# A change to a kernel

A Trainium2 kernel in raw Bass. Each change is traced through the code before it is run; then its result is given, and at the end why.

## The inputs

From the reference program:

~~~python
kernel_name = 'mk_xattn_ffn_d1_seqx_r8_e2d1ea'
~~~

The reference program's inputs, by name, type and shape:

~~~text
x: float32 [4, 256, 128]
ctx_768: float32 [4, 1601, 96]
L0_xattn_Wq: float32 [128, 512]
L0_xattn_Wk: float32 [96, 512]
L0_xattn_Wv: float32 [96, 512]
L0_xattn_Wo: float32 [512, 128]
L0_xattn_bo: float32 [128]
L0_ffn_router_w: float32 [128, 8]
L0_ffn_router_b: float32 [8]
L0_ffn_sw1: float32 [128, 256]
L0_ffn_sb1: float32 [256]
L0_ffn_sw2: float32 [256, 128]
L0_ffn_sb2: float32 [128]
L0_ffn_rw1: float32 [8, 128, 256]
L0_ffn_rb1: float32 [8, 256]
L0_ffn_rw2: float32 [8, 256, 128]
L0_ffn_rb2: float32 [8, 128]
~~~

## The kernel

This version passes the check below. Parts that the changes do not touch are left out, as marked.

~~~python
from contextlib import ExitStack
import concourse.bass as bass
from concourse import mybir
P = 128
WARM = 21
REST_1 = 3
TOP = 2
LAG = 3
SLOTS = 7
ALU = mybir.AluOpType
ACT = mybir.ActivationFunctionType
F32 = mybir.dt.float32
F32R = mybir.dt.float32r
AX = mybir.AxisListType
LN_EPS = 1e-5
def key_units(chunks):
    return [list(range(c, min(c + 2, chunks))) for c in range(0, chunks, 2)]
def plan(batches, pairs, chunks, heads_per_pair, tiles, blocks, halves, experts):
    n_units = len(key_units(chunks))
    order = [(b, p) for b in range(batches) for p in range(pairs)]
    n_order = len(order)
    maxima = [[("ring", ("max", b, p, i, t, k)) for k in range(blocks) for t in range(tiles)
               for i in range(heads_per_pair)] for b, p in order]
    couples = [maxima[0][i:i + heads_per_pair] for i in range(0, len(maxima[0]), heads_per_pair)]
    def keys(n):
        if n >= n_order:
            return []
        b, p = order[n]
        return [("ring", ("k", b, p, 0)), ("ring", ("q", b, p))] + [("ring", ("k", b, p, k)) for k in range(1, blocks)]
    first, second = keys(0), keys(1)
    v0 = [("v0", c) for c in range(chunks)]
    pieces = [sum(couples[i:i + 2], []) for i in range(0, len(couples), 2)]
    out = first[:2] + [("wv", 0)] + first[2:3] + [("ctx0", 3)] + pieces[0] + first[3:4] + v0[:2] + pieces[1]
    out += first[4:] + v0[2:4] + [("m", 0)] + pieces[2] + v0[4:6] + pieces[3]
    out += [("shift", order[0])] + [("stats", t) for t in range(1, batches)]
    rest = v0[6:]
    out += rest[:2]
    for i, x in enumerate(second):
        out += [x] + rest[2 + i:3 + i]
    out += rest[2 + len(second):]
    for n, (b, p) in enumerate(order):
        ahead = maxima[n + 1] if n + 1 < n_order else []
        out += ahead[:3]
        for u in range(n_units):
            out.append(("scores", (b, p, u)))
            out += ahead[2 * u + 3:2 * u + 5]
            if n == n_order - 1 and u == 1:
                out.append(("spread", order[n - 1]))
            if u == 2 and p == 2 and b:
                out.append(("norm", b - 1))
        if ahead:
            out.append(("shift", order[n + 1]))
        vs = [("ring", ("v", b, c)) for c in range(chunks)] if p == 0 and b else []
        projections = keys(n + 2)
        if 0 < n < n_order - 1:
            out.append(("spread", order[n - 1]))
        if vs:
            for i, x in enumerate(projections or vs[:1]):
                out += ([x] if projections else []) + vs[2 * i:2 * i + 2]
            out += vs[2 * len(projections or vs[:1]):]
        else:
            out += projections
        if n == 0:
            out += [("normal", t) for t in range(1, batches)]
        if n == 1:
            out += [("ring", ("xn", 0)), ("ring", ("xn", 1))]
        if b and p == 1:
            out += [("ring", ("y", b - 1)), ("roots", b - 1)]
        if p == 1 and b + 1 < batches:
            out += [("ctx", (b + 1, k)) for k in range(blocks)]
        half, full = b * halves // batches - 1, b and b % (batches // halves) == 0
        if b:
            out += [("ring", ("xt", b - 1))] * (p == 2)
            if full and p == 3:
                out += [("ring", ("router", half)), ("exp", half)]
            if b - 1 and (b - 1) % (batches // halves) == 0:
                out += [("rank", half)] * (p == 0) + [("ring", ("wrow", half))] * (p == 2)
        if n == n_order - 2:
            out += [("w2", e) for e in range(experts)]
        out += [("w1", k) for k, at in enumerate((0, 2, 3)) if n == at]
        out.append(("add", (b, p)))
        out += [("values", (b, p, u, j)) for u, unit in enumerate(key_units(chunks)) for j in range(len(unit))]
        out.append(("sums", (b, p)))
        if n == n_order - 2:
            out += [("w2_low", e) for e in range(experts)]
    return out
def expert_order(half, experts):
    return [experts] + list(range(experts)) if half == 0 else list(range(experts)) + [experts]
def plan_experts(experts, chunks, halves, last_pair):
    b = last_pair[0]
    last = halves - 1
    per = (experts + 1) * chunks
    parts = [(None,)] * last + [(0, 1)]
    amid = {0: [("spread", last_pair)], 1: [("ring", ("y", b))],
            6: [("ring", ("router", last)), ("exp", last)]}
    behind = {2: [("roots", b)], 3: [("norm", b)], 6: [("rank", last)], 7: [("ring", ("wrow", last))]}
    out, n, waiting, weighted = [], 0, [], []
    for h in range(halves):
        for turn, e in enumerate(expert_order(h, experts)):
            new = list(range(n, n + chunks))
            out += [("first", i) for i in new]
            if (h, turn) == (0, 5):
                out.append(("ring", ("xt", b)))
            out += [("weigh", i) for i in new if e < experts]
            if h == 0:
                out += amid.get(turn, [])
            out += [("split", i) for i in weighted]
            weighted = new
            waiting.append(new)
            if len(waiting) > LAG:
                out += [("second", (i, part)) for i in waiting.pop(0) for part in parts[i // per]]
            if h and turn == LAG - 1:
                out.append(("out", (h - 1, None)))
            if h and turn == LAG:
                out.append(("ring", ("back", h - 1, None)))
# ... lines 116 to 126 left out
def build(nc, x, ctxT, Wq, Wk, Wv, Wo, bo, router_w, router_b, sw1, sb1, sw2, sb2, rw1, rb1, rw2, rb2, out):
    B, S, D = x.shape
    C, L = ctxT.shape[1:]
    INNER = Wv.shape[1]
    E, _, H = rw1.shape
    DH = 64
    HEADS = INNER // DH
    PAIRS = HEADS // 2
    T = S // P
    NT = B * T
    FULL = L // P
    REST = L - FULL * P
    CH = FULL + 1
    UNITS = key_units(CH)
    NU = len(UNITS)
    BLOCKS = 4
    BW = -(-L // BLOCKS)
    BW += BW % 2
    SCALE = float(DH) ** -0.5
    NE = E + 1
    HK = H // P
    HALF = 512
    NHALF = B * S // HALF
    TH = HALF // P
    SPREAD_GROUPS = [[range(0, 4), range(4, E)]] + [[range(0, 1), range(1, 4), range(4, E)]] * (NHALF - 1)
    W1_PARTS = (slice(0, PAIRS - 1), slice(PAIRS - 1, PAIRS + 1), slice(PAIRS + 1, NE))
    WLO, W3, W4 = 32, 64, 96
    assert D == P and 2 * DH == P and 0 < REST <= W4
    steps = plan(B, PAIRS, CH, 2, T, BLOCKS, NHALF, NE) + plan_experts(E, HK, NHALF, (B - 1, PAIRS - 1))
    ring_list = [w for kind, w in steps if kind == "ring"]
    ring_no = {w: k for k, w in enumerate(ring_list)}
    sorts = [[w for w in ring_list if w[0] == name] for name in ("v", "back")]
    sorts.append([w for w in ring_list if w[0] not in ("v", "back")])
    nth = {w: k for some in sorts for k, w in enumerate(some)}
    O_BANK = 7
    kinds = [kind for kind, _ in steps]
    ring_banks, ring_last, held, early_last = [], [], {}, {}
    for n, (kind, w) in enumerate(steps):
        if kind == "ring":
            k = len(ring_banks)
            lowest = 2 if n < kinds.index("scores") else 4 if n < kinds.index("first") else 5
            if n > kinds.index("scores") and not early_last:
                early_last.update(held)
            if w[0] == "k" and n > kinds.index("scores"):
                last = (w[1] * PAIRS + w[2] - 1) * NU - 1
                ring_banks.append(2 * ((last - (w[3] < 2)) % 2) + w[3] % 2)
                ring_last.append(None)
                continue
            bank = min(range(lowest, O_BANK), key=lambda i: held.get(i, -1))
            ring_banks.append(bank)
            ring_last.append(held.get(bank))
            held[bank] = k
    LAST_OF_4 = max(k for k, bank in enumerate(ring_banks) if bank == 4)
    hi_no = {w: i for i, w in enumerate(w for w in ring_list if w[0] in ("k", "q"))}
    def quarter(i):
        return slice(i * BW, min((i + 1) * BW, L))
    def unit_no(b, p, u):
        return (b * PAIRS + p) * NU + u
    with ExitStack() as ctx:
        def sb(name, shape, dt=F32):
            return ctx.enter_context(nc.sbuf_tensor(name, shape, dt))
        def sem(name):
            return ctx.enter_context(nc.semaphore(name))
        ident = sb("ident", [P, P])
        x_sb = sb("x_sb", [P, NT, D])
        x1 = x_sb
        xn = sb("xn", [P, NT, D])
        stats = sb("stats", [P, NT, 6])
# ... lines 195 to 207 left out
        KQ = 2 * L + 4 * S
# ... lines 209 to 213 left out
        wv_hi = sb("wv_hi", [C, INNER], F32R)
        wv_lo = sb("wv_lo", [C, INNER], F32R)
        w_all = sb("w_all", [P, 2, 2, INNER], F32R)
        (wq_hi, wq_lo), (wk_hi, wk_lo) = ((w_all[0:rows, 0, i], w_all[0:rows, 1, i]) for i, rows in ((0, D), (1, C)))
        ones_r = sb("ones_r", [P, P], F32R)
        shift_rows = sb("shift_rows", [P, 2, S], F32R)
        wo_sb = sb("wo_sb", [P, PAIRS, D])
        maxes = sb("maxes", [P, 2, 2 * T, BLOCKS])
        neg_row = sb("neg_row", [P, 2, 2 * T], F32R)
        probs = sb("probs", [P, SLOTS, 2, 2 * S])
        wv_sb = probs[0:C, SLOTS - 1, 0, :]
        work = sb("work", [P, 2, 2 * PAIRS * S])
        psum_keys = work[:, 0, :].rearrange("p (a b c) -> p a b c", a=2, b=2)
        ones = sb("ones", [P, DH])
        rden = sb("rden", [P, 2, T])
        inverse = sb("inverse", [P, S])
        repeated = sb("repeated", [P, T, 2, DH])
        oT = work[:, 1, :].rearrange("p (a b c) -> p a b c", a=2, b=PAIRS)
        bo_sb = sb("bo_sb", [P, D])
        bias_rows = sb("bias_rows", [NE * HK, P])
        biasT = sb("biasT", [P, NE * HK])
        turned = sb("turned", [P, 1])
        w1_sb = work[:].rearrange("p a b -> p (a b)")[:, 4 * PAIRS * S - NE * H:].rearrange("p (e h) -> p e h", e=NE)
        w1_hi = sb("w1_hi", [D, NE, H], F32R)
        w1_lo = sb("w1_lo", [D, NE, H], F32R)
        w2_hi = sb("w2_hi", [P, NE, HK, D], F32R)
        w2_sb = raw[:].rearrange("p (e k d) -> p e k d", e=NE, k=HK)
        rw_sb = sb("rw_sb", [D, E])
        rw_hi = sb("rw_hi", [D, E], F32R)
        rw_lo = sb("rw_lo", [D, E], F32R)
        rb_sb = sb("rb_sb", [P, E])
# ... lines 245 to 260 left out
        HID = (B * PAIRS * NU - NU) % SLOTS
        hid = probs[:, HID:HID + 2].rearrange("p a b c -> p (a b) c")
        HIDW = (HID + 2) % SLOTS
        hid_w = probs[:, HIDW:HIDW + 4].rearrange("p a b c -> p (a b) c")
        SPLITS = KQ // HALF
        hid_hi, hid_lo = (t[:, 0:SPLITS * HALF].rearrange("p (n c) -> p n c", c=HALF) for t in (kq_hi, kq_lo))
        def w2_lo(e):
            per = L // (HK * D)
            t = (ctxT_hi_all, ctxT_lo_all)[e // per]
            return t[:, B % 2, e % per * HK * D:(e % per + 1) * HK * D].rearrange("p (k d) -> p k d", k=HK)
        ps = ctx.enter_context(nc.psum_tensor("ps", [P, 8, 512], F32))
        def score_banks(n):
            return ps[:, 2 * (n % 2):2 * (n % 2) + 2, :]
        def ring(k):
            return ps[:, ring_banks[k], :]
        lexp_bank, chosen_bank = (ps[:, O_BANK, i * TH * E:(i + 1) * TH * E].rearrange("p (t e) -> p t e", e=E)
                                  for i in range(2))
        def routing(w):
            return (lexp_bank, chosen_bank) if w == NHALF - 1 else (lexp[:], chosen[:])
        o_bank = ps[:, O_BANK, 0:S]
        sums_bank = ps[:, O_BANK, S:2 * S]
        HID_BANKS = (0, 1, 2, 4)
        HB = len(HID_BANKS)
        def hid_bank(n):
            return ps[:, HID_BANKS[n % HB], :]
        def spread_weights(h, e):
            if h == 0 and e < 4:
                return raw[:, e * HALF:(e + 1) * HALF]
            return v_sb[:, 4 + e if h else e - 4, :]
        def spread_group(h, e):
            return [group for group in SPREAD_GROUPS[h] if e in group][0]
        def out_bank(h, part):
            return ps[:, 3, :] if part is None else ps[:, (O_BANK, 3)[part], 0:S]
        def tokens(h, part):
            return slice(h * HALF, (h + 1) * HALF) if part is None else slice(h * HALF + part * S, h * HALF + part * S + S)
        ctx_hi_ready, ctx_lo_ready = sem("ctx_hi_ready"), sem("ctx_lo_ready")
        wv_hi_ready, w2_hi_ready = sem("wv_hi_ready"), sem("w2_hi_ready")
        kq_hi_ready, rden_ready = sem("kq_hi_ready"), sem("rden_ready")
        wrow_zero = sem("wrow_zero")
        v_taken = sem("v_taken")
        s_ctx0, s_wqk1 = [sem(f"loaded_ctx0_{i}") for i in range(BLOCKS)], sem("loaded_wqk1")
        s_wqk, s_x0, s_x, s_wv = sem("loaded_wqk"), sem("loaded_x0"), sem("loaded_x"), sem("loaded_wv")
        s_ctx = [sem(f"loaded_ctx{b}") for b in range(B)]
        s_wo, s_bias, s_w1, s_w2 = sem("loaded_wo"), sem("loaded_bias"), sem("loaded_w1"), sem("loaded_w2")
        s_shift = [sem(f"shifted_{pair}") for pair in range(B * PAIRS)]
        s_rw, s_b2, s_bo = sem("loaded_router"), sem("loaded_b2"), sem("loaded_bo")
        bo_added, b2_split = sem("bo_added"), sem("b2_split")
        pool_done = sem("pool_done")
        consts_ready = sem("consts_ready")
        w_split, w1_split = sem("w_split"), sem("w1_split")
        rstd_ready = sem("rstd_ready")
        var_ready = sem("var_ready")
        dve_done = sem("dve_done")
        setup_filled = sem("setup_filled")
        setup_taken = sem("setup_taken")
        xn0_ready, xn_ready = sem("xn0_ready"), sem("xn_ready")
        s_bias_turned = sem("bias_turned")
        ring_filled = sem("ring_filled")
        ring_taken = sem("ring_taken")
        sums_filled, sums_taken = sem("sums_filled"), sem("sums_taken")
        spread_filled, inverse_ready = sem("spread_filled"), sem("inverse_ready")
        repeated_ready = sem("repeated_ready")
        max_ready = sem("max_ready")
        scores_ready = sem("scores_ready")
        probs_ready = sem("probs_ready")
        values_done = sem("values_done")
        summed = sem("summed")
        v0_filled, v0_taken = sem("v0_filled"), sem("v0_taken")
        first_ready = sem("first_ready")
        w0_hi_ready, w0_ready, wq0_ready = sem("w0_hi_ready"), sem("w0_ready"), sem("wq0_ready")
        w_rest_hi_ready, w_rest_ready = sem("w_rest_hi_ready"), sem("w_rest_ready")
        logit_ready, lexp_ready, w_ready = sem("logit_ready"), sem("lexp_ready"), sem("w_ready")
        h_ready, hid_ready, hidw_ready = sem("h_ready"), sem("hid_ready"), sem("hidw_ready")
        hid_hi_ready, hid_lo_ready = sem("hid_hi_ready"), sem("hid_lo_ready")
        w2_split = sem("w2_split")
        w_rows_ready, s_rows = sem("w_rows_ready"), [sem(f"kept_rows_{h}") for h in range(NHALF)]
        rows_dram = nc.dram_tensor("weight_rows", (NHALF, E, HALF), F32, kind="Internal").ap()
# ... lines 338 to 341 left out
        def sums_done(b, p):
            return sums_taken, b * PAIRS + p + 1
        def taken(w):
            if w[0] == "v":
                return v_taken, nth[w] + 1
            if w[0] == "back":
                return out_ready, nth[w] + 1
            return ring_taken, nth[w] + 1
        def twice(rows):
            return rows.rearrange("p t (a r) -> p t a r", r=W3)
        def activations(n):
            return hid[:, n % 4, :] if items[n][1] == E else hid_w[:, n % 8, :]
        def key_parts(w):
            pair, k = w[1] * PAIRS + w[2], ring_no[w]
            if w[0] == "q":
                return q_hi[:, pair % 4, :], q_lo[:, pair % 4, :], ring(k)[:, 0:S]
            cs = quarter(w[3])
            first = cs.start - min(cs.start, L - BW)
            return k_hi[:, pair % 2, cs], k_lo[:, pair % 2, cs], ring(k)[:, first:first + cs.stop - cs.start]
        block = ctx.enter_context(nc.Block())
        items = [(h, e, k) for h in range(NHALF) for e in expert_order(h, E) for k in range(HK)]
        NI = len(items)
        LAST_LO = NI - 2 * HK
# ... lines 365 to 368 left out
        LAST_UNIT = B * PAIRS * NU
        LAST_PAIR = (B - 1, PAIRS - 1)
        HID_UNITS = LAST_UNIT - NU + 2
        HID_SUMS = (B * PAIRS - 1) * (NU - 1) + HID_UNITS - (LAST_UNIT - NU) - 1
        assert HID + 2 <= SLOTS and HIDW + 4 <= SLOTS and (HID_UNITS - 1) % SLOTS == HID + 1
        def adds(pair, u):
            return "dve" if u >= NU - 2 or pair == B * PAIRS - 1 else "pool"
# ... lines 376 to 395 left out
        def _(sp):
            xv = x_sb[:].rearrange("p (b j) d -> p b (j d)", j=T)
            xd = x.rearrange("b (p j) d -> p b (j d)", j=T)
            def spread_rows(h, i):
                group = SPREAD_GROUPS[h][i]
                for e in group:
                    sp.dma_start(spread_weights(h, e), rows_dram[h][e:e + 1, :].to_broadcast([P, HALF])
                                 ).then_inc(s_spread[h, group], 16)
            def keep_rows(h):
                sp.wait_ge(w_rows_ready, h + 1)
                sp.dma_start(rows_dram[h], w_rows).then_inc(s_rows[h], 16)
                sp.wait_ge(s_rows[h], 16)
            def load_ctx(b):
                if b:
                    sp.wait_ge(ctx_lo_ready, BLOCKS * b)
                for i in range(1 if b else BLOCKS):
                    cs = slice(0, L) if b else quarter(i)
                    sp.dma_start(ctx_raw[:, cs], ctxT[b][:, cs]).then_inc(s_ctx[b] if b else s_ctx0[i], 16)
            sp.dma_start(xv[:, 0:1], xd[:, 0:1]).then_inc(s_x0, 16)
            sp.dma_start(wk_sb[:, 0:P], Wk[:, 0:P]).then_inc(s_wqk, 16)
# ... lines 416 to 437 left out
            for kind, w in steps:
# ... lines 439 to 454 left out
                if kind == "scores" and w == (B - 2, 2, 0):
                    sp.wait_ge(ctx_lo_ready, BLOCKS * B)
                    sp.dma_start(w2_sb[:, 0:E], rw2.rearrange("e (k p) d -> p e k d", p=P)).then_inc(s_w2, 16)
                    sp.dma_start(w2_sb[:, E], sw2.rearrange("(k p) d -> p k d", p=P)).then_inc(s_w2, 16)
# ... lines 459 to 479 left out
        def _(pool):
            g = nc.gpsimd
            done = [0]
            def own(ins):
                done[0] += 1
                ins.then_inc(pool_done, 1)
            def then_own(ins):
                own(ins)
                pool.wait_ge(pool_done, done[0])
            def inverse_roots(tiles, round_no):
                pool.wait_ge(var_ready, round_no)
                if round_no == 1:
                    g.tensor_tensor(rstd[:, tiles], veps[:, tiles], neg_half[:, tiles], ALU.pow).then_inc(rstd_ready, 1)
                    return
                then_own(g.tensor_scalar(veps[:, tiles], mv[:, tiles, 1], LN_EPS, None, ALU.add))
                then_own(g.tensor_tensor(rstd[:, tiles], veps[:, tiles], neg_half[:, tiles], ALU.pow))
                then_own(g.tensor_tensor(shift[:, tiles], mv[:, tiles, 0], rstd[:, tiles], ALU.mult))
                g.tensor_scalar(shift[:, tiles], shift[:, tiles], -1.0, None, ALU.mult).then_inc(rstd_ready, 1)
            own(g.memset(ones[:], 1.0))
            own(g.memset(neg_half[:], -0.5))
# ... lines 500 to 506 left out
            def low_part(b, i):
                pool.wait_ge(ctx_hi_ready, BLOCKS * b + i + 1)
                cs = quarter(i)
                g.tensor_tensor(ctxT_lo[:, b % 2, cs], ctx_raw[:, cs], ctxT_hi[0:C, b % 2, cs].bitcast(F32),
                                ALU.subtract).then_inc(ctx_lo_ready, 1)
# ... lines 512 to 536 left out
            def added(b, p):
                pool.wait_ge(summed, (b * PAIRS + p + 1) * (NU - 1))
# ... lines 539 to 585 left out
        def _(act):
            def high_part(b, i):
                act.wait_ge(s_ctx[b] if b else s_ctx0[i], 16)
                if b >= 2:
                    act.wait_ge(scores_ready, unit_no(b - 1, 0, 0))
                cs = quarter(i)
                nc.scalar.copy(ctxT_hi[0:C, b % 2, cs], ctx_raw[:, cs]).then_inc(ctx_hi_ready, 1)
            def normal(src, tiles, round_no):
                act.wait_ge(rstd_ready, round_no)
                for t in tiles:
                    ins = nc.scalar.activation(xn[:, t, :], src[:, t, :], ACT.Identity, bias=shift[:, t:t + 1],
                                               scale=rstd[:, t:t + 1])
                ins.then_inc(xn_ready, 1)
            act.wait_ge(s_wqk, 32)
            nc.scalar.copy(wk_hi[:, 0:P], wk_sb[:, 0:P]).then_inc(w0_hi_ready, 1)
            nc.scalar.copy(wq_hi[:, 0:P], wq_sb[:, 0:P]).then_inc(w0_hi_ready, 1)
            for i in range(2):
                high_part(0, i)
            act.wait_ge(setup_filled, 1)
            nc.scalar.copy(xnT_hi[:, 0:S], ps[:, 7, 0:S]).then_inc(first_ready, 1)
            high_part(0, 2)
            for kind, w in steps:
                if kind == "m":
                    act.wait_ge(s_wqk1, 32)
                    nc.scalar.copy(wk_hi[:, P:INNER], wk_sb[:, P:INNER])
                    nc.scalar.copy(wq_hi[:, P:INNER], wq_sb[:, P:INNER]).then_inc(w_rest_hi_ready, 1)
                elif kind == "ctx0":
                    high_part(0, w)
                elif kind == "wv":
                    act.wait_ge(s_wv, 16)
                    nc.scalar.copy(wv_hi[:], wv_sb).then_inc(wv_hi_ready, 1)
                elif kind == "ring" and w[0] in ("k", "q"):
                    act.wait_ge(ring_filled, ring_no[w] + 1)
                    hi, _, src = key_parts(w)
                    nc.scalar.copy(hi, src).then_inc(kq_hi_ready, 1)
                elif kind == "ctx":
                    high_part(*w)
                elif kind == "sums":
                    pair = w[0] * PAIRS + w[1]
                    act.wait_ge(rden_ready, pair + 1)
                    if pair:
                        act.wait_ge(spread_filled, pair)
                    nc.scalar.copy(repeated[:], rden[:].rearrange("p h t -> p t h").unsqueeze(3)
                                   .to_broadcast([P, T, 2, DH])).then_inc(repeated_ready, 1)
                elif kind == "spread":
                    pair = w[0] * PAIRS + w[1]
                    act.wait_ge(spread_filled, pair + 1)
                    if pair:
                        act.wait_ge(sums_taken, pair)
                    nc.scalar.copy(inverse[:], sums_bank).then_inc(inverse_ready, 1)
                elif kind == "normal":
                    normal(x_sb, range(w * T, w * T + T), 2)
                elif kind == "norm":
                    if w == 0:
                        act.wait_ge(*taken(("xn", 1)))
                    normal(x1, range(w * T, (w + 1) * T), w + 3)
                elif kind == "ring" and w[0] == "v":
                    b, c = w[1:]
                    rows = P if c < FULL else REST
                    act.wait_ge(ring_filled, ring_no[w] + 1)
                    act.wait_ge(values_done, unit_no(b - 1, PAIRS - 1, c // 2) + 1)
                    nc.scalar.copy(v_sb[0:rows, c, :], ring(ring_no[w])[0:rows, :]).then_inc(v_taken, 1)
                elif kind == "w2":
                    if w == 0:
                        act.wait_ge(s_w2, 32)
                        act.wait_ge(scores_ready, unit_no(B - 1, 0, 0))
                    nc.scalar.copy(w2_hi[:, w], w2_sb[:, w]).then_inc(w2_hi_ready, 1)
                elif kind == "v0":
                    rows = P if w < FULL else REST
                    act.wait_ge(v0_filled, w + 1)
                    nc.scalar.copy(v_sb[0:rows, w, :], ps[0:rows, w % 2, :]).then_inc(v0_taken, 1)
                elif kind == "scores":
                    n, u = unit_no(*w), w[2]
                    act.wait_ge(scores_ready, n + 1)
                    if n == SLOTS - 1:
                        act.wait_ge(w_split, 1)
                    if n >= SLOTS:
                        act.wait_ge(values_done, n - SLOTS + 1)
                        pair, uu = (n - SLOTS) // NU, (n - SLOTS) % NU
                        act.wait_ge(summed, pair * (NU - 1) + max(uu, 1))
                    src, dst = score_banks(n), probs[:, n % SLOTS]
                    if u == NU - 1:
# ... lines 668 to 675 left out
                elif kind == "split":
# ... lines 677 to 681 left out
                    if items[n][1] == E:
                        act.wait_ge(hid_ready, n + 1)
                    else:
                        act.wait_ge(hidw_ready, weighed[n])
                    nc.scalar.copy(hid_hi[:, n % SPLITS, :], activations(n)).then_inc(hid_hi_ready, 1)
                elif kind == "first":
                    n, e, k = w, items[w][1], items[w][2]
# ... lines 689 to 693 left out
                    c = e * HK + k
                    nc.scalar.activation(hid[:, n % 4, :] if e == E else hid_bank(n), hid_bank(n), ACT.Gelu,
                                         bias=biasT[:, c:c + 1]).then_inc(hid_ready, 1)
        @block.vector
        def _(dve):
            v = nc.vector
            count = [0]
            def then_own(ins):
                count[0] += 1
                ins.then_inc(dve_done, 1)
                dve.wait_ge(dve_done, count[0])
            def halves(hi, lo, src, signal):
                then_own(v.tensor_copy(hi, src))
                v.tensor_tensor(lo, src, hi.bitcast(F32), ALU.subtract).then_inc(signal, 1)
            def moments(src, tiles):
                for t in tiles:
                    ins = v.bn_stats(stats[:, t, :], src[:, t, :])
                then_own(ins)
                for t in tiles:
                    ins = v.bn_aggr(mv[:, t, :], stats[:, t, :])
                return ins
            def quotient(b, p):
                pair = b * PAIRS + p
                dve.wait_ge(inverse_ready, pair + 1)
                if (b, p) in ((0, 0), (0, 2), (1, 0)):
                    dve.wait_ge(w1_split, ((0, 0), (0, 2), (1, 0)).index((b, p)) + 1)
                v.tensor_tensor(oT[:, b % 2, p, :], o_bank, inverse[:], ALU.mult).then_inc(sums_taken, 1)
            def mark_best(w):
                dve.wait_ge(logit_ready, w + 1)
                for t in range(TH):
                    ins = v.max(top8[:, t, :], logit[:, t, 0:E])
                then_own(ins)
                then_own(v.memset(top8[:, :, TOP:8], 1.0))
                for t in range(TH):
                    ins = v.match_replace(low[:, t, 0:E + 8 - TOP], top8[:, t, :], logit[:, t, 0:E + 8 - TOP], 1.0)
                then_own(ins)
                then_own(v.tensor_scalar(mask[:], low[:, :, 0:E], 0.5, None, ALU.is_gt))
            dve.wait_ge(s_x0, 16)
            then_own(moments(x_sb, range(T)))
            v.tensor_scalar(veps[:, 0:T], mv[:, 0:T, 1], LN_EPS, None, ALU.add).then_inc(var_ready, 1)
            dve.wait_ge(rstd_ready, 1)
            for t in range(T):
                ins = v.tensor_scalar(xn[:, t, :], x_sb[:, t, :], mv[:, t, 0:1], rstd[:, t:t + 1],
                                      ALU.subtract, ALU.mult)
            ins.then_inc(xn0_ready, 1)
            dve.wait_ge(w0_hi_ready, 2)
# ... lines 740 to 743 left out
            for kind, w in steps:
                if kind == "scores" and w[:2] == LAST_PAIR and w[2] < NU - 2:
                    add_probabilities(v, dve, then_own, w)
                if kind == "add":
                    add_probabilities(v, dve, then_own, (w[0], w[1], NU - 2))
                    add_probabilities(v, dve, then_own, (w[0], w[1], NU - 1))
                if kind == "sums":
                    dve.wait_ge(sums_filled, w[0] * PAIRS + w[1] + 1)
                    v.reciprocal(rden[:].rearrange("p h t -> p (h t)"), sums_bank[:, 0:2 * T]).then_inc(rden_ready, 1)
                if kind == "spread":
                    quotient(*w)
                if kind == "ring" and w[0] != "v":
# ... lines 756 to 770 left out
                    elif w[0] == "max":
                        _, b, p, i, t, blk = w
                        v.tensor_reduce(maxes[:, p % 2, i * T + t, blk:blk + 1], src[:, 0:BW], AX.X,
                                        ALU.max).then_inc(ring_taken, 1)
                        if (i, t, blk) == (1, T - 1, BLOCKS - 1):
                            dve.wait_ge(*taken(w))
                            pair = b * PAIRS + p
                            if pair >= 2:
# ... lines 779 to 781 left out
                    elif w[0] == "y":
                        dve.wait_ge(bo_added, 1)
                        tiles = range(b * T, (b + 1) * T)
                        v.tensor_tensor(x1[:, b * T:(b + 1) * T, :], src[:, 0:T * D].rearrange("p (t d) -> p t d", t=T),
                                        x_sb[:, b * T:(b + 1) * T, :], ALU.add).then_inc(ring_taken, 1)
                        dve.wait_ge(*taken(w))
                        moments(x1, tiles).then_inc(var_ready, 1)
                    elif w[0] == "xt":
                        halves(xnT_hi[:, b * S:(b + 1) * S], xnT_lo[:, b * S:(b + 1) * S], src[:, 0:S], ring_taken)
                    elif w[0] == "router":
# ... lines 792 to 797 left out
                        v.tensor_tensor(lg, src[:, 0:TH * E].rearrange("p (t e) -> p t e", e=E),
                                        rb_sb[:].unsqueeze(1).to_broadcast([P, TH, E]), ALU.add).then_inc(ring_taken, 1)
                        dve.wait_ge(*taken(w))
                        then_own(v.tensor_reduce(neg_lmax[:], lg, AX.X, ALU.max, negate=True))
                        v.tensor_tensor(lg, lg, neg_lmax[:].unsqueeze(2).to_broadcast([P, TH, E]), ALU.add
# ... lines 803 to 836 left out
                elif kind == "weigh":
# ... lines 838 to 846 left out
                    v.tensor_tensor(hid_w[:, n % 8, :], hid_bank(n), spread_weights(h, e),
                                    ALU.mult).then_inc(hidw_ready, 1)
                elif kind == "split":
                    n = w
# ... lines 851 to 865 left out
        def _(pe):
            mm, turn = nc.tensor.matmul, nc.tensor.transpose
            idr = ident[:]
            def three(dst, a_hi, a_lo, b_hi, b_lo, start=True, stop=True):
                mm(dst, a_hi, b_hi, start=start, stop=False)
                mm(dst, a_hi, b_lo, start=False, stop=False)
                return mm(dst, a_lo, b_hi, start=False, stop=stop)
            def keep_awake(n):
                for _ in range(n):
                    mm(ps[0:DH, 4, 0:DH], ones[:], ones[:], start=True, stop=True)
# ... lines 876 to 883 left out
            def ring_free(k):
                if ring_last[k] is not None:
                    pe.wait_ge(*taken(ring_list[ring_last[k]]))
            def row_sums(b, p):
                pair = b * PAIRS + p
                pe.wait_ge(summed, (pair + 1) * (NU - 1))
                for j in range(2 * T):
                    i, t = divmod(j, T)
                    for half in (slice(0, DH), slice(DH, P)):
                        tokens_of = slice(t * P + half.start, t * P + half.stop)
                        ins = mm(sums_bank[half, j:j + 1], psum_keys[:, pair % 2, i, tokens_of], ones[:, 0:1],
                                 start=True, stop=True)
                ins.then_inc(sums_filled, 1)
            def spread_inverses(b, p):
                pe.wait_ge(repeated_ready, b * PAIRS + p + 1)
                for t in range(T):
                    ins = mm(sums_bank[:, t * P:(t + 1) * P], repeated[:, t].rearrange("p h c -> p (h c)"), idr,
                             start=True, stop=True)
                ins.then_inc(spread_filled, 1)
            for kind, w in steps:
                if kind == "sums":
                    row_sums(*w)
                if kind == "spread":
                    spread_inverses(*w)
                if kind == "ring":
                    k = ring_no[w]
                    dst = ring(k)
                    b = w[1]
                    ring_free(k)
                    if w[0] == "xn":
                        pe.wait_ge(xn_ready, 2 + b)
                        t0 = T + 4 * b
                        t1 = min(t0 + 4, NT)
                        for t in range(t0, t1):
                            ins = turn(dst[:, (t - t0) * P:(t - t0 + 1) * P], xn[:, t, :], idr)
# ... lines 919 to 922 left out
                    elif w[0] == "q":
                        cols, q = slice(w[2] * P, (w[2] + 1) * P), slice(b * S, (b + 1) * S)
                        if w[2] == 0:
                            pe.wait_ge(*(taken(("xn", 1)) if b else (setup_taken, 1)))
                        if (b, w[2]) == (0, 0):
                            pe.wait_ge(wq0_ready, 1)
                        ins = three(dst[:, 0:S], wq_hi[:, cols], wq_lo[:, cols], xnT_hi[:, q], xnT_lo[:, q])
                    elif w[0] == "k":
                        cols, first = slice(w[2] * P, (w[2] + 1) * P), min(w[3] * BW, L - BW)
                        if (b, w[3]) == (0, 0):
                            pe.wait_ge(*((w_rest_ready, 1) if w[2] else (w0_ready, 1)))
                        pe.wait_ge(ctx_lo_ready, BLOCKS * b + w[3] + 1)
                        pair = b * PAIRS + w[2]
                        if pair >= 2:
                            pe.wait_ge(probs_ready, (pair - 1) * NU - (w[3] < 2))
                        ks = slice(first, first + BW)
                        ins = three(dst[:, 0:BW], wk_hi[:, cols], wk_lo[:, cols], ctxT_hi[:, b % 2, ks],
                                    ctxT_lo[:, b % 2, ks])
                    elif w[0] == "v":
                        c = w[2]
                        rows = P if c < FULL else REST
                        pe.wait_ge(ctx_lo_ready, BLOCKS * (b + 1))
                        ks = slice(c * P, c * P + rows)
                        ins = three(dst[0:rows, :], ctxT_hi[0:C, b % 2, ks], ctxT_lo[:, b % 2, ks], wv_hi[:], wv_lo[:])
                    elif w[0] == "max":
                        _, b, p, i, t, blk = w
                        k0 = min(blk * BW, L - BW)
                        pair, rows = b * PAIRS + p, slice(DH * i, DH * i + DH)
                        pe.wait_ge(kq_hi_ready, max(hi_no["q", b, p], hi_no["k", b, p, blk]) + 1)
                        ins = mm(dst[:, 0:BW], q_hi[rows, pair % 4, t * P:(t + 1) * P],
                                 k_hi[rows, pair % 2, k0:k0 + BW], start=True, stop=True)
                    elif w[0] == "y":
                        pe.wait_ge(*sums_done(b, PAIRS - 1))
                        pe.wait_ge(s_wo, 16)
                        for t in range(T):
                            for c in range(PAIRS):
                                ins = mm(dst[:, t * D:(t + 1) * D], oT[:, b % 2, c, t * P:(t + 1) * P], wo_sb[:, c, :],
                                         start=(c == 0), stop=(c == PAIRS - 1))
                    elif w[0] == "xt":
                        pe.wait_ge(xn_ready, B + b)
                        for t in range(T):
                            ins = turn(dst[:, t * P:(t + 1) * P], xn[:, b * T + t, :], idr)
                    elif w[0] == "router":
                        pe.wait_ge(w_split, 2)
                        pe.wait_ge(*taken(("xt", (b + 1) * B // NHALF - 1)))
                        for t in range(TH):
                            q = slice((b * TH + t) * P, (b * TH + t + 1) * P)
# ... lines 970 to 980 left out
                    ins.then_inc(ring_filled, 1)
                elif kind == "scores":
                    b, p, u = w
                    n, pair = unit_no(*w), b * PAIRS + p
# ... lines 985 to 987 left out
                    if n == 1:
                        for bank in (2, 3):
                            pe.wait_ge(*taken(ring_list[early_last[bank]]))
                    if u == 0:
                        following = (b * PAIRS + p + 1) // PAIRS, (p + 1) % PAIRS
                        pe.wait_ge(*taken(("k",) + ((b, p) if pair in (0, B * PAIRS - 1) else following) + (BLOCKS - 1,)))
                        pe.wait_ge(s_shift[pair], 64)
                    if n >= 2:
                        pe.wait_ge(probs_ready, n - 1)
                    banks = score_banks(n)
                    rows, n_c = (REST, 1) if u == NU - 1 else (P, 2)
                    for h in (1, 0):
                        dims = slice(DH * h, DH * h + DH)
                        mm(banks[0:rows, h, 0:n_c * S].rearrange("p (j s) -> p j s", j=n_c), ones_r[dims, 0:rows],
                           shift_rows[dims, p % 2, :].unsqueeze(1).to_broadcast([DH, n_c, S]), start=True, stop=False)
                    for j, c in enumerate(UNITS[u]):
                        ks = slice(c * P, c * P + rows)
                        hi, lo = k_hi[:, pair % 2, ks], k_lo[:, pair % 2, ks]
                        factors = ((hi, q_hi[:, pair % 4, :]), (hi, q_lo[:, pair % 4, :]), (lo, q_hi[:, pair % 4, :]))
                        for i, (keys, queries) in enumerate(factors):
                            for h in (1, 0):
                                dims = slice(DH * h, DH * h + DH)
                                ins = mm(banks[0:rows, h, j * S:(j + 1) * S], keys[dims], queries[dims],
                                         start=False,
                                         stop=(i == len(factors) - 1 and j == n_c - 1))
                    ins.then_inc(scores_ready, 1)
                elif kind == "values":
                    b, p, u, j = w
                    n, pair, c = unit_no(b, p, u), b * PAIRS + p, UNITS[u][j]
                    if j == 0:
                        pe.wait_ge(probs_ready, n + 1)
                        if u == 0 and pair:
                            pe.wait_ge(*sums_done(*divmod(pair - 1, PAIRS)))
                    rows = P if c < FULL else REST
                    if p == 0 and b:
                        pe.wait_ge(*taken(("v", b, c)))
                    for i in range(2):
                        h = 2 * p + i
                        ins = mm(o_bank[DH * i:DH * (i + 1), :], v_sb[0:rows, c, h * DH:(h + 1) * DH],
                                 probs[0:rows, n % SLOTS, i, j * S:(j + 1) * S], start=(c == 0), stop=(c == CH - 1))
                    if c == UNITS[u][-1]:
                        ins.then_inc(values_done, 1)
                elif kind == "v0":
                    c = w
                    rows = P if c < FULL else REST
                    pe.wait_ge(ctx_lo_ready, (c * P + rows - 1) // BW + 1)
                    if c == 0:
                        pe.wait_ge(w_split, 1)
                    if c >= 2:
# ... lines 1037 to 1040 left out
                elif kind == "first":
                    n, (h, e, k) = w, items[w]
                    if n == 0:
                        pe.wait_ge(probs_ready, B * PAIRS * NU)
                        pe.wait_ge(w1_split, 2)
                    if n == HID_BANKS.index(4):
                        pe.wait_ge(*taken(ring_list[LAST_OF_4]))
                    if n >= HB:
                        if items[n - HB][1] == E:
                            pe.wait_ge(hid_ready, n - HB + 1)
                        else:
                            pe.wait_ge(hidw_ready, weighed[n - HB])
                    pe.wait_ge(*taken(("xt", (h + 1) * B // NHALF - 1)))
                    q = slice(h * HALF, (h + 1) * HALF)
                    ks = slice(k * P, (k + 1) * P)
                    three(hid_bank(n), w1_hi[:, e, ks], w1_lo[:, e, ks], xnT_hi[:, q], xnT_lo[:, q]
                          ).then_inc(h_ready, 1)
                elif kind == "second":
# ... lines 1059 to 1062 left out
                    if n % per == 0:
# ... lines 1064 to 1066 left out
                        if h:
                            pe.wait_ge(outT_taken, h)
                        pe.wait_ge(*taken(("wrow", h)))
                        mm(acc, b2_parts[:], wT[:, q], start=True, stop=False)
                    pe.wait_ge(hid_lo_ready, n + 1)
# ... lines 1072 to 1078 left out
_INS = ["x", "ctx_T", "L0_xattn_Wq", "L0_xattn_Wk", "L0_xattn_Wv", "L0_xattn_Wo", "L0_xattn_bo",
        "L0_ffn_router_w", "L0_ffn_router_b", "L0_ffn_sw1", "L0_ffn_sb1", "L0_ffn_sw2", "L0_ffn_sb2",
        "L0_ffn_rw1", "L0_ffn_rb1", "L0_ffn_rw2", "L0_ffn_rb2"]
def kernel(**inputs):
# ... lines 1083 to 1090 left out
    for name in _INS:
        a = _np.ascontiguousarray(given[name])
        arrays[f"in_{name}_dram"] = a
        args.append(nc.dram_tensor(f"in_{name}_dram", a.shape, _mybir.dt.from_np(a.dtype), kind="ExternalInput").ap())
    shape = inputs["x"].shape
    out = nc.dram_tensor("out_0_dram", shape, _mybir.dt.from_np(_np.dtype("float32")), kind="ExternalOutput").ap()
# ... lines 1097 to 1100 left out
~~~

## The check

Each version is built for the chip and then run in the instruction-level simulator with its race detector on. The run must end, and the outputs must be finite and agree with the reference within bounds. A version can fail by a data race, a semaphore race, a deadlock, NaN or inf, wrong values, a read of memory that it has not written, or a refusal by the build. The simulator fills memory that was never written with NaN and refuses most reads of bytes that still belong to an earlier tile.

## Change 1, to the kernel above

~~~diff
--- before.py
+++ after.py
@@ -43,7 +43,7 @@
         out += ahead[:3]
         for u in range(n_units):
             out.append(("scores", (b, p, u)))
-            out += ahead[2 * u + 3:2 * u + 5]
+            out += ahead[2 * u + 4:2 * u + 6] if u else ahead[3:6]
             if n == n_order - 1 and u == 1:
                 out.append(("spread", order[n - 1]))
             if u == 2 and p == 2 and b:
@@ -52,8 +52,9 @@
             out.append(("shift", order[n + 1]))
         vs = [("ring", ("v", b, c)) for c in range(chunks)] if p == 0 and b else []
         projections = keys(n + 2)
-        if 0 < n < n_order - 1:
-            out.append(("spread", order[n - 1]))
+        spread = [("spread", order[n - 1])] if 0 < n < n_order - 1 else []
+        if projections:
+            projections = projections[:2] + spread + projections[2:]
         if vs:
             for i, x in enumerate(projections or vs[:1]):
                 out += ([x] if projections else []) + vs[2 * i:2 * i + 2]
@@ -75,6 +76,8 @@
                 out += [("ring", ("router", half)), ("exp", half)]
             if b - 1 and (b - 1) % (batches // halves) == 0:
                 out += [("rank", half)] * (p == 0) + [("ring", ("wrow", half))] * (p == 2)
+        if not projections:
+            out += spread
         if n == n_order - 2:
             out += [("w2", e) for e in range(experts)]
         out += [("w1", k) for k, at in enumerate((0, 2, 3)) if n == at]
@@ -172,10 +175,12 @@
                 ring_banks.append(2 * ((last - (w[3] < 2)) % 2) + w[3] % 2)
                 ring_last.append(None)
                 continue
-            bank = min(range(lowest, O_BANK), key=lambda i: held.get(i, -1))
+            with_o = w[0] == "max" and n > kinds.index("scores") and w[3:5] == (1, T - 1)
+            bank = O_BANK if with_o else min(range(lowest, O_BANK), key=lambda i: held.get(i, -1))
             ring_banks.append(bank)
             ring_last.append(held.get(bank))
             held[bank] = k
+    with_o = [k for k, bank in enumerate(ring_banks) if bank == O_BANK]
     LAST_OF_4 = max(k for k, bank in enumerate(ring_banks) if bank == 4)
     hi_no = {w: i for i, w in enumerate(w for w in ring_list if w[0] in ("k", "q"))}
     def quarter(i):
@@ -226,7 +231,7 @@
         psum_keys = work[:, 0, :].rearrange("p (a b c) -> p a b c", a=2, b=2)
         ones = sb("ones", [P, DH])
         rden = sb("rden", [P, 2, T])
-        inverse = sb("inverse", [P, S])
+        unscaled = sb("unscaled", [P, S])
         repeated = sb("repeated", [P, T, 2, DH])
         oT = work[:, 1, :].rearrange("p (a b c) -> p a b c", a=2, b=PAIRS)
         bo_sb = sb("bo_sb", [P, D])
@@ -318,7 +323,7 @@
         ring_filled = sem("ring_filled")
         ring_taken = sem("ring_taken")
         sums_filled, sums_taken = sem("sums_filled"), sem("sums_taken")
-        spread_filled, inverse_ready = sem("spread_filled"), sem("inverse_ready")
+        spread_filled, o_copied = sem("spread_filled"), sem("o_copied")
         repeated_ready = sem("repeated_ready")
         max_ready = sem("max_ready")
         scores_ready = sem("scores_ready")
@@ -624,15 +629,10 @@
                     pair = w[0] * PAIRS + w[1]
                     act.wait_ge(rden_ready, pair + 1)
                     if pair:
-                        act.wait_ge(spread_filled, pair)
+                        act.wait_ge(sums_taken, pair)
+                    nc.scalar.copy(unscaled[:], o_bank).then_inc(o_copied, 1)
                     nc.scalar.copy(repeated[:], rden[:].rearrange("p h t -> p t h").unsqueeze(3)
                                    .to_broadcast([P, T, 2, DH])).then_inc(repeated_ready, 1)
-                elif kind == "spread":
-                    pair = w[0] * PAIRS + w[1]
-                    act.wait_ge(spread_filled, pair + 1)
-                    if pair:
-                        act.wait_ge(sums_taken, pair)
-                    nc.scalar.copy(inverse[:], sums_bank).then_inc(inverse_ready, 1)
                 elif kind == "normal":
                     normal(x_sb, range(w * T, w * T + T), 2)
                 elif kind == "norm":
@@ -714,10 +714,10 @@
                 return ins
             def quotient(b, p):
                 pair = b * PAIRS + p
-                dve.wait_ge(inverse_ready, pair + 1)
+                dve.wait_ge(spread_filled, pair + 1)
                 if (b, p) in ((0, 0), (0, 2), (1, 0)):
                     dve.wait_ge(w1_split, ((0, 0), (0, 2), (1, 0)).index((b, p)) + 1)
-                v.tensor_tensor(oT[:, b % 2, p, :], o_bank, inverse[:], ALU.mult).then_inc(sums_taken, 1)
+                v.tensor_tensor(oT[:, b % 2, p, :], sums_bank, unscaled[:], ALU.mult).then_inc(sums_taken, 1)
             def mark_best(w):
                 dve.wait_ge(logit_ready, w + 1)
                 for t in range(TH):
@@ -896,6 +896,8 @@
                 ins.then_inc(sums_filled, 1)
             def spread_inverses(b, p):
                 pe.wait_ge(repeated_ready, b * PAIRS + p + 1)
+                behind = [ring_list[k] for k in with_o if ring_list[k][1] * PAIRS + ring_list[k][2] <= b * PAIRS + p + 2]
+                pe.wait_ge(*taken(behind[-1]))
                 for t in range(T):
                     ins = mm(sums_bank[:, t * P:(t + 1) * P], repeated[:, t].rearrange("p h c -> p (h c)"), idr,
                              start=True, stop=True)
@@ -948,6 +950,8 @@
                         _, b, p, i, t, blk = w
                         k0 = min(blk * BW, L - BW)
                         pair, rows = b * PAIRS + p, slice(DH * i, DH * i + DH)
+                        if k in with_o and pair >= 2:
+                            pe.wait_ge(o_copied, pair - 1)
                         pe.wait_ge(kq_hi_ready, max(hi_no["q", b, p], hi_no["k", b, p, blk]) + 1)
                         ins = mm(dst[:, 0:BW], q_hi[rows, pair % 4, t * P:(t + 1) * P],
                                  k_hi[rows, pair % 2, k0:k0 + BW], start=True, stop=True)
@@ -1018,6 +1022,8 @@
                         pe.wait_ge(probs_ready, n + 1)
                         if u == 0 and pair:
                             pe.wait_ge(*sums_done(*divmod(pair - 1, PAIRS)))
+                        elif u == 0:
+                            pe.wait_ge(*taken(("max", 0, 1, 1, T - 1, BLOCKS - 1)))
                     rows = P if c < FULL else REST
                     if p == 0 and b:
                         pe.wait_ge(*taken(("v", b, c)))
~~~

### Trace

1. The diff, hunk by hunk.
 - `plan`: the slices of `ahead` shift by one; `("spread", n-1)` goes after two entries of `projections`, or, when that list is empty, behind the router steps.
 - Bank table: a late max with `(i, t) == (1, T-1)` goes to `O_BANK` = 7; a list `with_o` appears.
 - `inverse` becomes `unscaled`, same shape [P, S]; `inverse_ready` becomes `o_copied`.
 - ACT: "sums" waits `sums_taken`, copies `o_bank` to `unscaled`, then fills `repeated`; the "spread" branch goes.
 - DVE `quotient`: waits `spread_filled` and multiplies `sums_bank` by `unscaled`.
 - PE: `spread_inverses` waits for the last bank-7 max; a bank-7 max waits `o_copied`; values of pair 0 wait for a max of pair 1.

2. Sizes. `x` is [4, 256, 128], so S=256 and T=2, and `sums_bank` is `S:2 * S` in a 512-column bank. Four-pair batches and the two xn rings fit B=4, PAIRS=4, 16 pairs and NHALF=2. Each pair has 4·2·2 = 16 maxima. The old slices reach index 2·NU+2, so 16 entries need NU ≥ 7. With NU=7, HID=105%7=0, HIDW=2, HID_UNITS=107 and 106%7=1=HID+1, which meets the assertion. NU=8 also meets it.

3. Are all maxima still emitted once? Start gives 0..2. u=0 gives 3..5, u=1 gives 6,7, u=2 gives 8,9, u=3 gives 10,11, u=4 gives 12,13, u=5 gives 14,15, and u=6 is empty. All 16 appear, in order, before `shift`.

4. Which go to bank 7? The order is k outer, t, then i, so `(1, 1)` is at indices 3, 7, 11, 15. Index 3 of pair 1 follows the first "scores" step, and pair 0 is wholly earlier. Pairs 1..15 give four each, 60 in all. BW is at most 512, inside one bank, but it covers both `o_bank` and `sums_bank`. Other rings, the late keys on banks 0..3 apart, still choose from `range(lowest, O_BANK)`, so `LAST_OF_4` and `early_last[2]`, `early_last[3]` keep their meaning.

5. First trip, n=0: what did bank 7 hold before max (pair 1, block 0)? `held.get(7)` is None, so `ring_free` waits for nothing, and `pair >= 2` is false. The setup tile in `ps[:, 7, 0:S]` was the last user. PE already waited `(setup_taken, 1)` for q of pair 0, earlier in its own stream. The DVE setup lines are partly left out; the signal's name and its use before xnT reads cover the taking.
 The next bank-7 writer is values of pair 0. The new `elif u == 0` waits for max (0,1,1,1,3), the last of the four, and DVE increments `ring_taken` in order. That closes the first trip.

6. Middle trip, n=5. At its start bank 7 holds o of pair 4 and its row sums. Max of pair 6 waits `o_copied >= 5`, and pair 4's copy is the fifth increment. That copy waited `rden_ready >= 5`, after DVE's `reciprocal` read the sums columns. Both halves are consumed before the overwrite.

7. Can the inverse spread land on an unread max? Spread of pair 4 comes in n=5 after k0 and q of pair 7. `behind` takes pairs up to 4+2=6, so the last is block 3 of pair 6, whose step precedes the spread in every engine's stream. PE waits until DVE has reduced it.
 For spread 14 and 15 the list stops at pair 15, which is already taken.

8. After the spread, DVE reads `sums_bank` (the only PSUM input) and `unscaled` in SBUF, legal by the Trainium skill's PSUM page, which allows one PSUM tensor input. Values of pair 5 wait `sums_taken >= 5`, which is quotient 4. Thus o and sums are rewritten only after that read. `start=True` in the row sums clears has_written bits, not data, and the values group is already stopped.

9. Who orders `unscaled`? ACT writes it for pair n after `sums_taken >= n`, so quotient n-1 has read it. Quotient n waits `spread_filled`, which follows `repeated_ready`, incremented by the ACT copy issued after the o copy. The Trainium skill's TensorE page calls ACT's queue strict FIFO, and the `wk_hi`/`wq_hi` pair under one `w_rest_hi_ready` uses the same single signal. The same chain keeps spread 14 and 15 in bank 7 behind the o read, so no two engines share the bank.

10. The removed `act.wait_ge(spread_filled, pair)` protected `repeated`. `sums_taken >= pair` implies quotient pair-1, which waited `spread_filled >= pair`, so the new wait is stronger. `rden` is rewritten by `reciprocal` n only after `sums_filled`; PE had then passed `sums_taken >= n`, hence the older `repeated` copy had read `rden`.

11. Do these waits form a cycle? PE in n+1 runs three maxima and scores u=0, then needs `o_copied >= n+1`. ACT has "sums" n ahead of those scores, and it needs only `rden_ready >= n+1` and `sums_taken >= n`. DVE reaches `reciprocal` n before any step of n+1. The row sums precede them on PE, so the chain runs backwards in the step list only. At the tail, sums 15 needs quotient 14, placed after scores (15,1), and spread 14 needs `repeated_ready >= 15` from ACT's sums 14. All are earlier steps.

12. Plan corners. n=0: `spread` is empty. n=1..13: `projections` has six entries. With `vs` of 13 chunks the loop hands out 12, and `vs[12:]` the last; a 15-chunk list leaves 3, also appended. n=14: empty projections, spread 13 added once after xt and wrow. n=15: the branch at u=1 serves pair 14. Spread 15 is in `amid`. Y of batch b-1, at p=1, follows its spread at p=0. The `w1_split` waits for pairs 0, 2, 4 stay in iterations 1, 3, 5, behind "w1" at 0, 2, 3.

13. Does the max moved one unit earlier harm `maxes` or `neg_row`? Both alternate by pair, and shift n-1 lies two iterations back. Lines 779 to 781 are left out; for `pair >= 2` they presumably guard that reuse, and no guess is built on them. The key banks 0..3 and their `probs_ready` waits depend on pair and NU, untouched.

14. Expert phase: `lexp_bank` and `chosen_bank` use bank 7 only for half 1. Its logits follow y of batch 3, which waits `sums_done` of pair 15, so no o or spread read remains. `add_probabilities` and the rest of `plan_experts` are left out and not edited.

15. Weighing: no access was found unordered, no group is cut open, and arithmetic is the same product with its factors exchanged. The riskiest access is the max matmul over the previous pair's o; `pe.wait_ge(o_copied, pair - 1)` closes it, with `pe.wait_ge(*taken(behind[-1]))` on the far side. The forecast is a pass, with the left-out setup lines as the main residue.

Verdict before the run: it passes the check (chance of passing: 87 in 100).

### Result

The version passed the check. It also gave the right result on a Trainium2 chip.

## Why change 1 passed

A near version failed with a data race:

~~~text
PsumBankConflict: PSUM bank conflict (core 0): PE WRITE(ps) and the earlier DVE READ(ps) both use PSUM bank 7, partitions 0-31, and nothing orders them: the earlier instruction is DVE instruction #64 and engine PE is only synchronized with DVE instructions through #61.
Prior Instruction I-1859 : DVE TensorReduce wait:S[ring_filled]>=42 out=[dt.float32@maxes_set+31:[[32, 128], [1, 1]]] in=[dt.float32@ps_set+3584:[[4096, 128], [1, 402]]] op=AluOpType.max axis=AxisListType.X  update:S[ring_taken]++1
[cut]
~~~

From that version to this one:

~~~diff
--- before.py
+++ after.py
@@ -1023,4 +1023,6 @@
                         if u == 0 and pair:
                             pe.wait_ge(*sums_done(*divmod(pair - 1, PAIRS)))
+                        elif u == 0:
+                            pe.wait_ge(*taken(("max", 0, 1, 1, T - 1, BLOCKS - 1)))
                     rows = P if c < FULL else REST
                     if p == 0 and b:
~~~

Bank 7 now takes turns as the previous pair's `o_bank` and `sums_bank` and as a score tile for the maxima at `(1, T - 1)`. The weakest hand-over is the first. Maxima of pair 1 use bank 7 during n=0, just before PE writes the values of pair 0. From pair 1 on, values wait on `sums_done`. That implies the previous quotient and, through `spread_inverses`, the wait `pe.wait_ge(*taken(behind[-1]))`. Pair 0 has no earlier spread, so only the `elif u == 0` wait on `("max", 0, 1, 1, T - 1, BLOCKS - 1)` covers it.

The near version lacks those two lines. Its message names a DVE `TensorReduce` of bank 7 (`ps_set+3584`, 7·512) writing `maxes_set+31`, which is 16+3·4+3: odd pair, i=1, t=1, last block. That is likely exactly this maximum, with the values matmul of pair 0 as the PE write. PE was synchronized only through DVE #61, while the read is #64.

The deciding rule comes from the message and agrees with the PSUM page: two engines on one bank and quadrant need an order. In the other direction, `pe.wait_ge(o_copied, pair - 1)` keeps a maximum off an uncopied o tile. The chip run gave the right result for this version; no chip run of the near version is shown.

The trace in hindsight. The forecast was right. Step 5 decided the place the near version broke: it names values of pair 0 as the next bank-7 writer and the new wait on the last of four maxima. Steps 6 to 8 close the later turns. The message's 402 columns give BW=402, hence 13 chunks and NU=7, which settles the choice left open in steps 2 and 12. Step 13 guessed at left-out lines ("presumably guard") without building on them; step 5 leaned on unseen setup lines, and step 14 left `add_probabilities` unseen. The pass supports all three without showing those lines.

To carry over. When a PSUM bank gains a second kind of tile, check each hand-over in both directions, and check the first trip separately, because a wait chained through the previous pair does not exist there.
